# A change to a kernel

A Trainium2 kernel in raw Bass. Each change is traced through the code before it is run; then its result is given, and at the end why.

## The inputs

From the reference program:

~~~python
kernel_name = 'mk_seq_postln_d2_jaxref_r4_04b8f1'
~~~

The reference program's inputs, by name, type and shape:

~~~text
L0_attn_hidden_states: float32 [1, 2048, 512]
L0_attn_Wq: float32 [512, 512]
L0_attn_Wk: float32 [512, 512]
L0_attn_Wv: float32 [512, 512]
L0_attn_Wo: float32 [512, 512]
L0_attn_bank_weights: float32 [16, 4]
L0_attn_memories: float32 [4, 16, 32, 32]
L0_attn_memory_norms: float32 [4, 16, 32]
L0_ffn_wa: float32 [512, 16]
L0_ffn_rg: float32 [16, 512, 256]
L0_ffn_rgb: float32 [16, 256]
L0_ffn_rw1: float32 [16, 512, 256]
L0_ffn_rb1: float32 [16, 256]
L0_ffn_rw2: float32 [16, 256, 512]
L0_ffn_rb2: float32 [16, 512]
L0_ffn_sg: float32 [2, 512, 256]
L0_ffn_sgb: float32 [2, 256]
L0_ffn_sw1: float32 [2, 512, 256]
L0_ffn_sb1: float32 [2, 256]
L0_ffn_sw2: float32 [2, 256, 512]
L0_ffn_sb2: float32 [2, 512]
L1_attn_qw: float32 [512, 512]
L1_attn_qb: float32 [512]
L1_attn_kw: float32 [512, 512]
L1_attn_kb: float32 [512]
L1_attn_vw: float32 [512, 512]
L1_attn_vb: float32 [512]
L1_attn_fw1: float32 [32, 64]
L1_attn_fb1: float32 [64]
L1_attn_fw2: float32 [64, 64]
L1_attn_fb2: float32 [64]
L1_attn_ow: float32 [512, 512]
L1_attn_ob: float32 [512]
L1_ffn_gate_w: float32 [512, 64]
L1_ffn_bias: float32 [64]
L1_ffn_w_gate: float32 [64, 512, 192]
L1_ffn_w_up: float32 [64, 512, 192]
L1_ffn_w_down: float32 [64, 192, 512]
L1_ffn_ws_gate: float32 [512, 192]
L1_ffn_ws_up: float32 [512, 192]
L1_ffn_ws_down: float32 [192, 512]
~~~

## The kernel

This version passes the check below. Parts that the changes do not touch are left out, as marked.

~~~python
from contextlib import ExitStack
import numpy as np
import concourse.bass as bass
import concourse.mybir as mybir
F32 = mybir.dt.float32
F32R = mybir.dt.float32r
BF16 = mybir.dt.bfloat16
I32 = mybir.dt.int32
U32 = mybir.dt.uint32
ALU = mybir.AluOpType
ACT = mybir.ActivationFunctionType
AX = mybir.AxisListType
P = 128
T = 2048
# ... lines 15 to 22 left out
class Core:
    def __init__(self, nc, ctx, io):
        self.nc, self.ctx, self.io = nc, ctx, io
        self.sems = []
        self.s_rows = nc.alloc_semaphore(name="rows_stored")
        self.bank = [ctx.enter_context(nc.psum_tensor(f"bank{i}", [P, 512], F32)) for i in range(8)]
    def sem(self, name):
        self.sems.append(self.nc.alloc_semaphore(name=name))
        return self.sems[-1]
# ... lines 32 to 35 left out
    def sb(self, name, shape, dt=F32, ctx=None):
        return (ctx or self.ctx).enter_context(self.nc.sbuf_tensor(name, shape, dt))
# ... lines 38 to 66 left out
def ln_apply(k, vec, tile):
    return vec.tensor_scalar(k.x[:, tile, :], k.x[:, tile, :], k.mv[:, tile, 0:1], k.rstd[:, tile:tile + 1],
                             ALU.subtract, ALU.mult)
def attention0(k):
    nc, bank, io = k.nc, k.bank, k.io
    NB, G, HG, DH = 4, 4, 4, 32
    with ExitStack() as ctx:
        sb = lambda name, shape, dt=F32: k.sb("a0_" + name, shape, dt, ctx)
# ... lines 75 to 83 left out
        ones = sb("ones", [P, P])
# ... lines 85 to 98 left out
        s_zero, s_mask = k.sem("a0_mem_zeroed"), k.sem("a0_mask_made")
# ... lines 100 to 147 left out
        with nc.Block() as block:
# ... lines 149 to 166 left out
            def _(pool):
                pool.memset(ones[:, :], 1.0).then_inc(s_ones, 1)
                pool.memset(mem_hi[:, :, :].bitcast(F32), 0.0).then_inc(s_zero, 1)
                pool.memset(mem_lo[:, :, :].bitcast(F32), 0.0).then_inc(s_zero, 1)
                pool.memset(head_mask[:, :], 0.0).then_inc(s_zero, 1)
                pool.wait_ge(s_zero, 3)
# ... lines 173 to 190 left out
            def _(pe):
# ... lines 192 to 202 left out
                def query(c, m):
                    u, s = 4 * c + m, c % 2
                    if u == 0:
                        pe.wait_ge(s_nrm, 16)
                        pe.wait_ge(s_ones, 1)
                        pe.matmul(bank[7][:, 0:G * NB], ones[:, :], nrm_raw[:, :], start=True, stop=True).then_inc(s_ns, 1)
# ... lines 209 to 257 left out
            def _(act):
                def weights_hi():
# ... lines 260 to 262 left out
                    act.wait_ge(s_zero, 3)
# ... lines 264 to 294 left out
            def _(vec):
                def bank_weights():
# ... lines 297 to 299 left out
                    over = lambda a: a[:, :, :].unsqueeze(3).to_broadcast([P, G, HG, NB])
# ... lines 301 to 310 left out
                    vec.tensor_tensor(by_n(bw), by_n(bw), over(bsum), ALU.mult).then_inc(s_c, 1)
                    vec.wait_ge(s_c, 6)
                    vec.tensor_tensor(by_n(bw), by_n(bw), act_n[:, :].unsqueeze(1).unsqueeze(1).to_broadcast([P, G, HG, NB]),
                                      ALU.mult).then_inc(s_c, 1)
                def memories():
                    vec.wait_ge(s_nrm, 16)
                    vec.wait_ge(s_mask, HG)
                    vec.tensor_tensor(nrm_f[:, :, :], nrm_raw[:, :].unsqueeze(2).to_broadcast([P, G * NB, HG]),
                                      head_mask[:, :].unsqueeze(1).to_broadcast([P, G * NB, HG]), ALU.mult).then_inc(s_c, 1)
# ... lines 320 to 351 left out
                def weights(c):
# ... lines 353 to 364 left out
                    vec.tensor_tensor(w, w, bw[:, :, :, :].rearrange("p g n h -> p (g n h)").unsqueeze(1)
                                      .to_broadcast([P, TC, 64]), ALU.mult).then_inc(s_rw, 1)
                    vec.wait_ge(s_rw, 2 * c + 2)
                def read(v):
# ... lines 369 to 372 left out
                    vec.tensor_tensor(read_n[:, v % 2, :].rearrange("p (a e) -> p a e", e=DH),
                                      bank[4 + v % 2][:, :].rearrange("p (a e) -> p a e", e=DH),
                                      rw[:, c % 2, j, g * 16:g * 16 + 16].unsqueeze(2).to_broadcast([P, 16, DH]),
                                      ALU.mult).then_inc(s_rn, 1)
# ... lines 377 to 398 left out
def three_stages(eng, n, first, second, third, ahead=no_work, between=no_work, prepare=no_work, unroll=2, lead=3):
    def step(g):
        for stage, item in ((ahead, g + lead), (first, g + 1), (between, g - 1), (prepare, g + 1), (second, g), (third, g - 1)):
            if 0 <= item < n:
                stage(item // unroll, item % unroll)
    rounds = (n - lead - 1) // unroll
    for g in range(-lead, unroll + 1):
        step(g)
    with eng.Fori(1, rounds) as i:
        for q in range(unroll):
            at = lambda stage, item: stage(i + item // unroll, item % unroll)
            at(ahead, q + lead + 1)
            at(first, q + 2)
            at(between, q)
            at(prepare, q + 2)
            at(second, q + 1)
            at(third, q)
    for g in range(unroll * rounds + 1, n + 1):
        step(g)
def started(h):
    return not (isinstance(h, int) and h == 0)
E0 = 16
GRP = P
NG0 = (2 * T) // GRP + E0 - 1
NGA = NG0 + 1
U0 = 4
NH0 = NGA // U0
F0 = 256
def experts0_shared(k):
    nc, bank, io = k.nc, k.bank, k.io
    NS, FB = 2, F0 // P
    NU = NS * FB
    rt = lambda name, shape, dt=F32: k.sb("r0_" + name, shape, dt, k.moe_ctx)
    k.slot = k.sb("r0_slot", [P, 2, NT], I32, k.table_ctx)
# ... lines 433 to 439 stand in the diff
        wa_raw = sb("wa_raw", [P, KD, E0])
        sraw = sb("sraw", [P, 2, 2 * KD * F0])
        comb_aug = sb("comb_aug", [P, NT, EA])
        b2 = sraw[0:EA, 1, 0:D]
        comb_t = sraw[0:EA, 1, D:3 * D].rearrange("p (c t) -> p c t", c=2)
        w1_hi, w1_lo = sb("w1_hi", [P, NS, 2, KD, F0], F32R), sb("w1_lo", [P, NS, 2, KD, F0], F32R)
        w2_hi, w2_lo = sb("w2_hi", [P, NU, D], F32R), sb("w2_lo", [P, NU, D], F32R)
        gb, ub = sb("gb", [P, NU]), sb("ub", [P, NU])
        xt_hi, xt_lo = sb("xt_hi", [P, KD, T], F32R), sb("xt_lo", [P, KD, T], F32R)
        ge = sb("ge", [P, CH])
        hf = sb("hf", [P, 2, CH])
        h_hi, h_lo = sb("h_hi", [P, NU, CH], F32R), sb("h_lo", [P, NU, CH], F32R)
        aff = sb("aff", [P, NT, E0])
        top, arg = sb("top", [P, NT, 8]), sb("arg", [P, NT, 8], U32)
        argf = sb("argf", [P, 2, NT])
        onehot = sb("onehot", [P, 2, NT, E0])
        sel = sb("sel", [P, NT * E0], BF16)
        upper, ones = sb("upper", [P, P], BF16), sb("ones", [P, P], BF16)
        run_a, run_b = sb("run_a", [P, NT, E0]), sb("run_b", [P, NT, E0])
        tot = sb("tot", [P, NT, E0])
        cnt_i = sb("cnt_i", [P, E0], I32)
        groups, ends, start2 = sb("groups", [P, E0]), sb("ends", [P, E0]), sb("start2", [P, E0])
        ones16 = sb("ones16", [P, E0])
# ... lines 463 to 466 left out
        iota_e, iota_p, iota_g = sb("iota_e", [P, E0]), sb("iota_p", [P, P]), sb("iota_g", [P, NGA])
        tok = sb("tok", [P, NT])
        at_row = lambda a: xt_hi[:, a // 4 % 4, a % 4 * P:(a % 4 + 1) * P]
        at_col = sb("at_col", [P, 2 * NT, NGA], F32R)
# ... lines 471 to 473 left out
        gsel = sb("gsel", [P, NG0, E0])
        gef = sb("gef", [P, NG0])
        load_f, same = sb("load_f", [P, NG0]), sb("same", [P, NGA])
        part, part_e = sb("part", [P, 1]), sb("part_e", [P, 1])
# ... lines 478 to 483 left out
        s_gu, s_ge, s_h, s_hlo = k.sem("s0_gate_up"), k.sem("s0_gelu"), k.sem("s0_hidden"), k.sem("s0_hidden_split")
# ... lines 485 to 489 left out
        s_sel, s_pre, s_tab = k.sem("s0_selected"), k.sem("s0_prefix"), k.sem("s0_table")
        s_row, s_col = k.sem("s0_rows_made"), k.sem("s0_cols_made")
        s_rowfree = k.sem("s0_rows_used")
        with nc.Block() as block:
# ... lines 494 to 511 left out
            def _(pool):
# ... lines 513 to 515 left out
                pool.memset(ones[:, :], 1.0).then_inc(s_const, 1)
                pool.memset(ones16[:, :], 1.0).then_inc(s_const, 1)
                pool.memset(comb_aug[:, :, :], 1.0).then_inc(s_const, 1)
                for a, n in ((iota_e, E0), (iota_p, P), (iota_g, NGA)):
# ... lines 520 to 529 left out
            def _(pe):
                def turn(c):
# ... lines 532 to 552 left out
                def gate_up(c, u):
# ... lines 554 to 567 left out
                    mm.then_inc(s_gu, 1)
# ... lines 569 to 577 left out
                def down(c):
# ... lines 579 to 592 left out
                def prefix():
                    pe.wait_ge(s_sel, 1)
                    pe.wait_ge(s_const, 10)
                    pe.matmul(bank[0][:, 0:256], upper[:, :], sel[:, :], start=True, stop=True)
                    pe.matmul(bank[0][:, 256:512], ones[:, :], sel[:, :], start=True, stop=True).then_inc(s_pre, 1)
                def table(n):
# ... lines 599 to 601 left out
                    for a in range(n * 8, n * 8 + 8):
                        pe.matmul(bank[1][:, 0:NGA], at_row(a), at_col[:, a, :], start=(a == 0),
                                  stop=(a == 2 * NT - 1)).then_inc(s_rowfree, 1)
                turn(0)
                pe.wait_ge(s_wlo, 1)
                for c in range(NC):
                    if c + 1 < NC:
                        turn(c + 1)
# ... lines 610 to 613 left out
                gate_up(0, 0)
                gate_up(0, 1)
                prefix()
                gate_up(0, 2)
                gate_up(0, 3)
                for c in range(NC):
                    if c == 0:
                        turn_comb(0)
                    for u in range(NU):
                        if c + 1 < NC:
                            if u == 1:
                                down(c)
                                turn_comb(c + 1)
                            gate_up(c + 1, u)
# ... lines 628 to 631 left out
                down(NC - 1)
            @block.scalar
            def _(act):
# ... lines 635 to 664 left out
                for n in range(NC * NU):
# ... lines 666 to 669 left out
                    act.wait_ge(s_gu, n + 1)
# ... lines 671 to 674 left out
            def _(vec):
                done = [0]
                def step(ins):
                    ins.then_inc(s_r, 1)
                    done[0] += 1
# ... lines 680 to 684 left out
                def hidden(c, u):
# ... lines 686 to 693 left out
                    vec.scalar_tensor_tensor(hfn, up, ub[:, u:u + 1], ge[:, :], ALU.add, ALU.mult).then_inc(s_h, 1)
# ... lines 695 to 698 left out
                def residual(c):
                    if c == 0:
                        vec.wait_ge(k.s_rows, 16 * NC)
                    for i in range(4 * c, 4 * c + 4):
                        vec.wait_ge(s_dn, i + 1)
                        vec.scalar_tensor_tensor(k.x[:, i, :], k.x[:, i, :], 2.0, bank[6 + i % 2][:, :],
                                                 ALU.mult, ALU.add).then_inc(s_res, 1)
                def top2():
# ... lines 707 to 716 left out
                    step(vec.tensor_tensor(onehot[:, :, :, :].rearrange("p k t e -> p (k t) e"),
                                           iota_e[:, :].unsqueeze(1).to_broadcast([P, 2 * NT, E0]),
                                           argf[:, :, :].rearrange("p k t -> p (k t)").unsqueeze(2).to_broadcast([P, 2 * NT, E0]),
                                           ALU.is_equal))
                    sync()
                    vec.tensor_tensor(sel[:, :], onehot[:, 0, :, :].rearrange("p t e -> p (t e)"),
                                      onehot[:, 1, :, :].rearrange("p t e -> p (t e)"), ALU.add).then_inc(s_sel, 1)
# ... lines 724 to 727 left out
                    step(vec.tensor_tensor(k.weight[:, :, :], top[:, :, 0:2].rearrange("p t k -> p k t"),
                                           rsum[:, :].unsqueeze(1).to_broadcast([P, 2, NT]), ALU.mult))
                    sync()
                    step(vec.tensor_tensor(prod[:, :, :], onehot[:, :, :, :].rearrange("p k t e -> p (k t) e"),
                                           k.weight[:, :, :].rearrange("p k t -> p (k t)").unsqueeze(2).to_broadcast([P, 2 * NT, E0]),
                                           ALU.mult))
# ... lines 734 to 736 left out
                def positions():
# ... lines 738 to 748 left out
                    step(vec.tensor_scalar(cnt_i[:, :], a[:, NT - 1, :], 1 / GRP, (GRP - 1) / GRP + FLOOR, ALU.mult, ALU.add))
# ... lines 750 to 754 left out
                    step(vec.tensor_tensor_scan(ends[:, :], ones16[:, :], groups[:, :], 0.0, ALU.mult, ALU.add))
                    step(vec.tensor_tensor(prod[:, :, :].rearrange("p (k t) e -> p k (t e)", k=2),
                                           onehot[:, :, :, :].rearrange("p k t e -> p k (t e)"),
                                           flat(b).unsqueeze(1).to_broadcast([P, 2, NT * E0]), ALU.mult))
# ... lines 759 to 762 left out
                    step(vec.tensor_scalar(fl_i[:, :], posk[:, :], 1 / P, FLOOR, ALU.mult, ALU.add))
                    sync()
                    step(vec.tensor_tensor(prod[:, :, :], onehot[:, :, :, :].rearrange("p k t e -> p (k t) e"),
                                           start2[:, :].unsqueeze(1).to_broadcast([P, 2 * NT, E0]), ALU.mult))
# ... lines 767 to 769 left out
                    step(vec.scalar_tensor_tensor(pp[:, :], fl[:, :], -float(P), posk[:, :], ALU.mult, ALU.add))
# ... lines 771 to 773 left out
                    step(vec.scalar_tensor_tensor(k.slot[:, :, :].rearrange("p k t -> p (k t)"), st[:, :], float(P), pp[:, :],
                                                  ALU.mult, ALU.add))
                def columns():
                    step(vec.tensor_tensor(at_col[:, :, :], iota_g[:, :].unsqueeze(1).to_broadcast([P, 2 * NT, NGA]),
                                           st[:, :].unsqueeze(2).to_broadcast([P, 2 * NT, NGA]), ALU.is_equal))
                    sync()
                    for kk in range(2):
                        last = vec.tensor_tensor(at_col[:, kk * NT:(kk + 1) * NT, :], at_col[:, kk * NT:(kk + 1) * NT, :].bitcast(F32),
                                                 tok[:, :].unsqueeze(2).to_broadcast([P, NT, NGA]), ALU.mult)
                    last.then_inc(s_col, 1)
                def rows(n):
                    if n == 0:
                        vec.wait_ge(s_gu, NU)
                    if n >= 2:
                        vec.wait_ge(s_rowfree, 8 * (n - 1))
                    shape = [P, 4, P]
                    for a in (8 * n, 8 * n + 4):
                        vec.tensor_tensor(xt_hi[:, a // 4 % 4, 0:CH].rearrange("p (r s) -> p r s", r=4),
                                          iota_p[:, :].unsqueeze(1).to_broadcast(shape), pp[:, a:a + 4].unsqueeze(2).to_broadcast(shape),
                                          ALU.is_equal).then_inc(s_row, 1)
                def group_tables():
                    step(vec.tensor_tensor(gsel[:, :, :], iota_g[:, 0:NG0].unsqueeze(2).to_broadcast([P, NG0, E0]),
                                           ends[:, :].unsqueeze(1).to_broadcast([P, NG0, E0]), ALU.is_ge))
                    sync()
                    step(vec.tensor_reduce(gef[:, :], gsel[:, :, :], AX.X, ALU.add))
                    sync()
                    step(vec.tensor_scalar(gef[:, :], gef[:, :], float(E0 - 1), None, ALU.min))
                    step(vec.tensor_scalar(part_e[:, :], part[:, :], 32.0, -32.0, ALU.is_ge, ALU.mult))
                    sync()
                    step(vec.tensor_tensor(part_e[:, :], part[:, :], part_e[:, :], ALU.add))
# ... lines 804 to 810 stand in the diff
                split_lo(0, wa_lo[:, :, 0:E0], wa_raw[:, :, :], wa_hi[:, :, 0:E0])
                for n in range(4 * NC):
                    vec.wait_ge(s_thi, n + 1)
                    t = slice(n // 4 * CH, (n // 4 + 1) * CH)
                    vec.tensor_tensor(xt_lo[:, n % 4, t], bank[n % 2][:, :], xt_hi[:, n % 4, t], ALU.subtract).then_inc(s_tlo, 1)
                    if n in (7, 11):
                        s = (n - 7) // 4
                        split_lo(1 + s, w1_lo[:, s, :, :, :].rearrange("p a b n -> p (a b n)"), sraw[:, s, :],
                                 w1_hi[:, s, :, :, :].rearrange("p a b n -> p (a b n)"))
                top2()
                vec.wait_ge(s_b, 32)
                hidden(0, 0)
                split_lo(3, w2_lo[:, :, :].rearrange("p u n -> p (u n)"), sraw[:, 0, :], w2_hi[:, :, :].rearrange("p u n -> p (u n)"))
                hidden(0, 1)
                positions()
                hidden(0, 2)
                columns()
                hidden(0, 3)
                for c in range(NC):
                    for u in range(NU):
                        if c + 1 < NC:
                            if u == 0:
                                residual(c)
                            hidden(c + 1, u)
                        if c == 1:
                            rows(u)
                    if c == 1:
                        vec.wait_ge(s_rowfree, 2 * NT)
                        step(vec.tensor_copy(k.token_of[:, :], bank[1][:, 0:NGA]))
                    if c == 2:
                        group_tables()
                residual(NC - 1)
def experts0_routed(k):
    nc, bank, io = k.nc, k.bank, k.io
    FB = F0 // P
    U = U0
    with ExitStack() as ctx:
        two = lambda name, shape, dt=F32: [k.sb(f"e0_{name}{p}", shape, dt, ctx) for p in range(2)] * 2
        four = lambda name, shape, dt=F32: [k.sb(f"e0_{name}{p}", shape, dt, ctx) for p in range(U)]
        W1 = KD * 2 * F0
        raw = four("raw", [P, W1 + FB * D])
        w1_raw, w2_raw = [r[:, 0:W1] for r in raw], [r[:, W1:] for r in raw]
        w1_hi, w1_lo = two("w1_hi", [P, KD * 2 * F0], F32R), two("w1_lo", [P, KD * 2 * F0], F32R)
# ... lines 854 to 861 stand in the diff
        ht_hi, ht_lo = two("ht_hi", [P, FB * P], F32R), two("ht_lo", [P, FB * P], F32R)
        y = four("y", [P, D])
        each = lambda name: [k.sem(f"e0_{name}{p}") for p in range(U)]
# ... lines 865 to 871 stand in the diff
        s_ht, s_hh, s_hlo = sem("hidden_turned"), sem("hidden_hi"), sem("hidden_lo")
        s_dn, s_ysb = sem("down"), sem("results")
        nothing = lambda h, p: None
        past = lambda h, p, n: not (isinstance(h, int) and U * h + p < n)
        y_rows = k.y0.rearrange("(g p) d -> g p d", p=P)
        with nc.Block() as block:
            @block.sync
            def _(sp):
                for r in (0, 32):
                    sp.dma_start(b1_raw[r:r + E0, :], io["b1"]).then_inc(s_b1, 16)
                def store(h, p):
                    sp.wait_ge(s_ysb, U * h + p + 1)
                    sp.dma_start(y_rows[bass.ds(NH0 * p + h, 1)].rearrange("g p d -> p (g d)"), y[p][:, :]).then_inc(s_y[p], 16)
                three_stages(sp, NG0, nothing, nothing, store, unroll=U)
                for p in range(U):
                    sp.wait_ge(s_y[p], 16 * ((NG0 + U - 1 - p) // U))
            @block.gpsimd
            def _(pool):
                def rows(h, p):
                    if h:
                        pool.wait_ge(s_g[p], 16 * h)
                        pool.wait_ge(s_tps, U * (h - 1) + p + 1)
                    c = NH0 * p + h
                    pool.indirect_dma_start(xg[p][:, :], None, k.rows, bass.IndirectOffsetOnAxis(k.token_of[:, c:c + 1], 0)
                                            ).then_inc(s_g[p], 16)
                def weights(h, p):
                    if h:
                        pool.wait_ge(s_w[p], 16 * h)
                        pool.wait_ge(s_wlo, U * (h - 1) + p + 1)
                        pool.wait_ge(s_vlo, U * (h - 1) + p + 1)
                    c = NH0 * p + h
                    pool.indirect_dma_start(raw[p][:, :], None, io["w_expert0"], bass.IndirectOffsetOnAxis(k.load_of[:, c:c + 1], 0),
                                            bounds_check=E0 * P - 1, oob_is_err=False).then_inc(s_w[p], 16)
# ... lines 905 to 930 stand in the diff
            def _(pe):
                def turn(h, p):
                    pe.wait_ge(s_g[p], 16 * (h + 1))
                    if past(h, p, 2):
                        pe.wait_ge(s_tlo, U * h + p - 1)
                    for b in range(KD):
                        mm = pe.transpose(bank[p % 2][:, b * P:(b + 1) * P], xg[p][:, b * P:(b + 1) * P], k.ident[:, :])
                    mm.then_inc(s_tps, 1)
                def gate_up(h, p):
# ... lines 940 to 946 stand in the diff
                        pe.wait_ge(s_h, g - 1)
                    out = bank[2 + p % 2][:, :]
# ... lines 949 to 955 stand in the diff
                        pe.wait_ge(s_hlo, U * h + p - 1)
                    for f in range(FB):
                        mm = pe.transpose(bank[4 + p % 2][:, f * P:(f + 1) * P], hf[p][:, f * P:(f + 1) * P], k.ident[:, :])
                    mm.then_inc(s_ht, 1)
                def down(h, p):
                    g = U * h + p
                    pe.wait_ge(s_hlo, g + 1)
                    pe.wait_ge(s_vlo, g + 1)
                    if past(h, p, 2):
                        pe.wait_ge(s_ysb, g - 1)
                    for f in range(FB):
                        t, c = slice(f * P, (f + 1) * P), slice(f * D, (f + 1) * D)
# ... lines 968 to 974 stand in the diff
                    act.wait_ge(s_tps, U * h + p + 1)
                    act.activation(xt_hi[p][:, :], bank[p % 2][:, :], ACT.Copy).then_inc(s_thi, 1)
                def weights_hi(h, p):
                    g = U * h + p
                    act.wait_ge(s_w[p], 16 * (h + 1))
                    if past(h, p, 2):
                        act.wait_ge(s_gu, g - 1)
                    act.activation(w1_hi[p][:, :], w1_raw[p], ACT.Copy).then_inc(s_whi, 1)
                def hidden_hi(h, p):
                    g = U * h + p
                    act.wait_ge(s_ht, g + 1)
                    if past(h, p, 2):
                        act.wait_ge(s_dn, g - 1)
                    act.activation(ht_hi[p][:, :], bank[4 + p % 2][:, 0:FB * P], ACT.Copy).then_inc(s_hh, 1)
                def gelu(h, p):
                    g = U * h + p
                    if past(h, p, 2):
                        act.wait_ge(s_dn, g - 1)
                    act.activation(w2_hi[p][:, :], w2_raw[p], ACT.Copy).then_inc(s_vhi, 1)
                    act.wait_ge(s_gu, g + 1)
                    if past(h, p, 2):
                        act.wait_ge(s_h, g - 1)
                    act.activation(ge[p][:, :], bank[2 + p % 2][:, 0:F0], ACT.Gelu).then_inc(s_ge, 1)
                three_stages(act, NG0, turned_hi, gelu, nothing, between=hidden_hi, prepare=weights_hi, unroll=U)
            @block.vector
# ... lines 1000 to 1006 stand in the diff
                vec.tensor_tensor(b1[lo_rows, :], b1_raw[lo_rows, :], b1_hi[lo_rows, :], ALU.subtract).then_inc(s_b1lo, 1)
                def weights_lo(h, p):
                    vec.wait_ge(s_whi, U * h + p + 1)
                    vec.tensor_tensor(w1_lo[p][:, :], w1_raw[p], w1_hi[p][:, :], ALU.subtract).then_inc(s_wlo, 1)
                def turned_lo(h, p):
                    vec.wait_ge(s_thi, U * h + p + 1)
                    vec.tensor_tensor(xt_lo[p][:, :], bank[p % 2][:, :], xt_hi[p][:, :], ALU.subtract).then_inc(s_tlo, 1)
                def hidden_lo(h, p):
                    vec.wait_ge(s_hh, U * h + p + 1)
                    vec.tensor_tensor(ht_lo[p][:, :], bank[4 + p % 2][:, 0:FB * P], ht_hi[p][:, :], ALU.subtract).then_inc(s_hlo, 1)
                def hidden(h, p):
                    g = U * h + p
                    vec.wait_ge(s_ge, g + 1)
                    if past(h, p, 2):
                        vec.wait_ge(s_ht, g - 1)
                    vec.tensor_tensor(hf[p][:, :], ge[p][:, :], bank[2 + p % 2][:, F0:2 * F0], ALU.mult).then_inc(s_h, 1)
                def results(h, p):
                    g = U * h + p
                    vec.wait_ge(s_dn, g + 1)
                    if past(h, p, U):
                        vec.wait_ge(s_y[p], 16 * h)
                    vec.tensor_copy(y[p][:, :], bank[6 + p % 2][:, :]).then_inc(s_ysb, 1)
                three_stages(vec, NG0, turned_lo, hidden, results, between=hidden_lo, prepare=weights_lo, unroll=U)
# ... lines 1030 to 1032 left out
def attention1(k):
    with ExitStack() as ctx:
        xt = tuple(k.sb("a1_xt_" + n, [P, KD, T], F32R, ctx) for n in ("hi", "lo"))
        sb = lambda name, shape, dt=F32: k.sb("a1_" + name, shape, dt, ctx)
# ... lines 1037 to 1044 left out
def attention1_keys(k, xt, w):
# ... lines 1046 to 1049 left out
    with ExitStack() as ctx:
        sb = lambda name, shape, dt=F32: k.sb("k1_" + name, shape, dt, ctx)
# ... lines 1052 to 1072 left out
        sem = lambda n: k.sem("k1_" + n)
        s_kw, s_vw, s_fw, s_kb, s_vb, s_fb = (sem(n) for n in ("kw_loaded", "vw_loaded", "fw1_loaded", "kb_loaded", "vb_loaded", "fb1_loaded"))
        s_zero, s_whi, s_wlo = sem("zeroed"), sem("weight_hi"), sem("weight_split")
# ... lines 1076 to 1088 left out
        def schedule(turn=idle, keys=idle, tile=idle, before_tile=idle, after_tile=idle, combine=idle, rstd=idle, normalise=idle):
            for c in range(3):
# ... lines 1091 to 1094 left out
                if c < 2:
                    turn(2 * c)
                    turn(2 * c + 1)
            keys(0)
            keys(1)
            for i in range(NT):
# ... lines 1101 to 1104 left out
                if i + 4 < NT:
                    turn(i + 4)
# ... lines 1107 to 1117 left out
        with nc.Block() as block:
            @block.sync
            def _(sp):
# ... lines 1121 to 1128 left out
                sp.wait_ge(s_zero, 13)
# ... lines 1130 to 1139 left out
            def _(pool):
# ... lines 1141 to 1146 left out
                pool.memset(fw1_hi[:, :].bitcast(F32), 0.0).then_inc(s_zero, 1)
                pool.memset(fw1_lo[:, :].bitcast(F32), 0.0).then_inc(s_zero, 1)
                pool.memset(part[:, :], 0.0).then_inc(s_zero, 1)
                pool.memset(rest[:, :], 0.0).then_inc(s_zero, 1)
                pool.memset(ones_f[:, :], 1.0).then_inc(s_zero, 1)
                pool.memset(vf[:, :], 1.0).then_inc(s_zero, 1)
                pool.memset(kv[:, :, :], 0.0).then_inc(s_zero, 1)
                pool.memset(vsum[:, :], 0.0).then_inc(s_zero, 1)
                pool.wait_ge(s_zero, 8)
                pool.memset(part[0:1, :], 1.0).then_inc(s_zero, 1)
                pool.memset(rest[0:2, :], 1.0).then_inc(s_zero, 1)
                pool.wait_ge(s_zero, 10)
                pool.memset(rest[0:1, :], 0.0).then_inc(s_zero, 1)
                pool.memset(w["fw2"][:, :], 0.0).then_inc(s_zero, 1)
                pool.memset(w["fw2_t"][:, :], 0.0).then_inc(s_zero, 1)
# ... lines 1162 to 1181 left out
            def _(pe):
                def turn(n):
# ... lines 1184 to 1240 left out
                schedule(turn, keys, tile, after_tile=sums)
            @block.scalar
            def _(act):
# ... lines 1244 to 1246 left out
                def turn(n):
# ... lines 1248 to 1282 left out
                schedule(turn, keys, tile, before_tile=tile_end)
            @block.vector
            def _(vec):
# ... lines 1286 to 1288 left out
                def feature_weights():
                    vec.wait_ge(s_fw, 64)
                    vec.wait_ge(s_zero, 11)
# ... lines 1292 to 1304 left out
                    vec.tensor_scalar(fb_lo[:, :], fb_lo[:, :], rest[:, 0:1], None, ALU.mult).then_inc(s_c, 1)
                    vec.wait_ge(s_c, 7)
                    for h in range(4):
                        last = vec.scalar_tensor_tensor(fb_hl[:, h, :], fb_hi[:, :], part[:, 0:1], fb_lo[:, :], ALU.mult, ALU.add)
                    last.then_inc(s_wlo, 1)
                def turn(n):
# ... lines 1311 to 1343 left out
                def combine(i):
                    xi, y = k.x[:, i, :], landing(i)
                    vec.wait_ge(gathered(i), 32 * users_before(i))
                    vec.scalar_tensor_tensor(xi, y[:, 0, :], k.weight[:, 0, i:i + 1], xi, ALU.mult, ALU.add).then_inc(s_first, 1)
                    vec.wait_ge(s_first, i + 1)
                    vec.scalar_tensor_tensor(xi, y[:, 1, :], k.weight[:, 1, i:i + 1], xi, ALU.mult, ALU.add).then_inc(s_used, 1)
# ... lines 1350 to 1355 left out
                schedule(turn, keys, tile, combine=combine, normalise=normalise)
# ... lines 1357 to 1369 left out
def attention1_queries(k, xt, w):
# ... lines 1371 to 1377 left out
    with ExitStack() as ctx:
        sb = lambda name, shape, dt=F32: k.sb("q1_" + name, shape, dt, ctx)
        raw, fw2, fw2_t, fb2 = w["raw"], w["fw2"], w["fw2_t"], w["fb2"]
        kv, vsum, qb, fb1 = w["kv"], w["vsum"], w["qb"], w["fb1"]
        b_vec, b_cols, ones = sb("b_vec", [P, 1]), sb("b_cols", [P, P]), sb("ones", [P, P])
# ... lines 1383 to 1394 left out
        sem = lambda n: k.sem("q1_" + n)
        s_qw, s_small, s_ow, s_obl = w["s_qw"], w["s_small"], sem("ow_loaded"), sem("ob_loaded")
        s_zero, s_ps, s_b, s_kv2, s_m = (sem(n) for n in ("zeroed", "memory_products", "bias_made", "kv2_made", "memory"))
# ... lines 1398 to 1406 left out
        def schedule(query, features, features_hi, numerator, turn, project):
            query(0)
            for u in range(NU + KD + 1):
# ... lines 1410 to 1416 left out
                work = {1: ((numerator, i),), 2: ((numerator, i + 1), (turn, i)),
                        3: ((project, i), (turn, i + 1)), 0: ((project, i - 1),)}[u % KD]
                for stage, tile in work:
                    if tile >= 0:
                        stage(tile)
        with nc.Block() as block:
# ... lines 1423 to 1432 left out
            def _(pool):
                pool.memset(ones[:, :], 1.0).then_inc(s_zero, 1)
                pool.memset(kv2[:, :, :], 0.0).then_inc(s_zero, 1)
# ... lines 1436 to 1450 left out
            def _(pe):
# ... lines 1452 to 1484 left out
                def turn(i):
# ... lines 1486 to 1502 left out
                def memory_in():
                    pe.wait_ge(s_small, 16 * 9)
                    pe.wait_ge(s_zero, 2)
                    pe.matmul(bank[6][:, HV:HV + 2], fw2[:, :], ones[:, 0:2], start=True, stop=True).then_inc(s_ps, 1)
                    for a in range(2):
                        pe.matmul(bank[4 + a][:, 0:HV], ones[:, :], vsum[:, a * HV:(a + 1) * HV], start=True, stop=True).then_inc(s_ps, 1)
# ... lines 1509 to 1520 left out
                schedule(query_and_memory, features, lambda u: None, numerator, turn, project)
            @block.scalar
            def _(act):
# ... lines 1524 to 1542 left out
                def turn(i):
# ... lines 1544 to 1554 left out
                schedule(query, features, features_hi, numerator, turn, lambda i: None)
            @block.vector
            def _(vec):
                def memory_sums():
# ... lines 1559 to 1561 left out
                    vec.tensor_scalar(b_cols[:, :], ones[:, :], b_vec[:, 0:1], None, ALU.mult).then_inc(s_b, 1)
                    pairs = lambda t, c: t.rearrange("p (q v) -> p q v", v=VA)[:, :, c]
                    for a in range(2):
                        for h in range(2):
                            r, c = slice(h * FM, (h + 1) * FM), slice(h * (DH1 + 1), (h + 1) * (DH1 + 1))
                            vec.tensor_scalar(kv2[r, 4 * a:4 * a + 4, c], pairs(bank[4 + a][r, 0:HV], c), b_vec[r, 0:1], None,
                                              ALU.mult).then_inc(s_kv2p, 1)
# ... lines 1569 to 1584 left out
                def query(u):
                    if u == 0:
                        vec.wait_ge(s_zero, 2)
# ... lines 1588 to 1601 left out
                def divide(i):
# ... lines 1603 to 1619 left out
                    vec.tensor_tensor(attn[:, s, :].rearrange("p (h e) -> p h e", e=DH1), nh[:, :, 0:DH1],
                                      den[:, s, :].unsqueeze(2).to_broadcast([P, H1, DH1]), ALU.mult).then_inc(s_at, 1)
# ... lines 1622 to 1646 left out
def experts1_shared(k):
    nc, bank, io = k.nc, k.bank, k.io
    EG = E1 // G1
    rt = lambda name, shape, dt=F32: k.sb("r1_" + name, shape, dt, k.moe_ctx)
    k.token_of = rt("token_of", [CAP, E1], I32)
    k.target_of = rt("target_of", [CAP, E1], I32)
    k.s_sums0, k.s_sums1 = k.sem("e1_first_sums_begun"), k.sem("e1_second_sums_begun")
    k.w1_first = rt("w1_first", [P, KD, 2 * F1])
    with ExitStack() as before:
        xt_hi, xt_lo = (k.sb("s1_xt_" + n, [P, KD, T], F32R, before) for n in ("hi", "lo"))
    k.w1_early = [k.w1_first] + [rt(f"w1_early{p}", [P, KD, 2 * F1]) for p in range(1, 7)]
    k.w2_early = [rt(f"w2_early{q}", [P, 3, D]) for q in range(3)]
    k.xg_early = [rt(f"xg_early{p}", [CAP, D + E1]) for p in range(4)]
    rt("early_rest", [P, 2 * KD * T - 9 * KD * 2 * F1 - 4 * (D + E1)])
# ... lines 1661 to 1663 left out
    with ExitStack() as ctx:
        sb = lambda name, shape, dt=F32: k.sb("s1_" + name, shape, dt, ctx)
# ... lines 1666 to 1689 left out
        sel = sb("sel", [P, NT * E1], BF16)
        upper, ones = sb("upper", [P, P], BF16), sb("ones", [P, P], BF16)
# ... lines 1692 to 1699 left out
        sem = lambda n: k.sem("s1_" + n)
# ... lines 1701 to 1704 left out
        s_gu, s_act, s_h, s_hh, s_hlo = sem("gate_up"), sem("gate_up_read"), sem("hidden"), sem("hidden_hi"), sem("hidden_split")
        s_dn, s_ys, s_res = sem("down"), sem("down_copied"), sem("residual")
        s_const, s_r = sem("constants"), sem("route_chain")
        s_sel, s_pre = sem("selected"), sem("prefix")
# ... lines 1709 to 1715 left out
        def schedule(gate_up, down, ahead=0):
            gate_up(0)
            gate_up(1)
            for c in range(NC):
                if ahead and c + 1 < NC:
                    gate_up(2 * c + 2)
                down(c)
                for u in range(2 * c + 2 + ahead, min(2 * c + 4, NU)):
                    gate_up(u)
        with nc.Block() as block:
            @block.sync
            def _(sp):
# ... lines 1728 to 1737 left out
                for c in range(NC):
                    sp.dma_start(k.sums[1][0:T, :].rearrange("(c j p) d -> c p j d", p=P, j=TC)[c],
                                 zeros.unsqueeze(1).to_broadcast([P, TC, D])).then_inc(k.s_sums1, 16)
# ... lines 1741 to 1749 left out
                sp.wait_ge(s_gu, NU)
# ... lines 1751 to 1757 left out
            def _(pool):
# ... lines 1759 to 1761 left out
                pool.memset(ones[:, :], 1.0).then_inc(s_const, 1)
# ... lines 1763 to 1774 left out
                def gate_up(u):
# ... lines 1776 to 1778 left out
                    pool.tensor_tensor(hf[:, u % 2, :], si[:, :], up[:, :], ALU.mult).then_inc(s_h, 1)
# ... lines 1780 to 1783 left out
                def down(c):
# ... lines 1785 to 1791 left out
                schedule(gate_up, down)
                pool.wait_ge(s_gu, NU)
# ... lines 1794 to 1799 left out
            def _(pe):
                def turn(c):
# ... lines 1802 to 1822 left out
                def gate_up(u):
# ... lines 1824 to 1835 left out
                    mm.then_inc(s_gu, 1)
                def down(c):
# ... lines 1838 to 1854 left out
                def prefix():
                    pe.wait_ge(s_sel, 1)
                    pe.wait_ge(s_const, 7)
                    for a in range(2):
                        pe.matmul(bank[a][:, :], upper[:, :], sel[:, a * CH:(a + 1) * CH], start=True, stop=False)
                        for d in range(1, 8 * a + 8):
                            first, last = max(8 * a, d), 8 * a + 8
                            mm = pe.matmul(bank[a][:, (first - 8 * a) * E1:], ones[:, :], sel[:, (first - d) * E1:(last - d) * E1],
# ... lines 1863 to 1872 left out
                turn(0)
                pe.wait_ge(s_wlo, 1)
                for c in range(NC):
                    if c + 1 < NC:
                        turn(c + 1)
# ... lines 1878 to 1881 left out
                schedule(gate_up, down, ahead=1)
            @block.scalar
            def _(act):
# ... lines 1885 to 1907 left out
                def gate_up(u):
                    act.wait_ge(s_gu, u + 1)
# ... lines 1910 to 1917 left out
                def down(c):
# ... lines 1919 to 1925 left out
                schedule(gate_up, down)
            @block.vector
            def _(vec):
                done = [0]
                def step(ins):
                    ins.then_inc(s_r, 1)
                    done[0] += 1
# ... lines 1933 to 1937 left out
                def choose():
                    vec.wait_ge(s_b, 16)
                    vec.wait_ge(s_sc, 2)
                    step(vec.tensor_tensor(biased[:, :, :], scores[:, :, :], bias[:, :].unsqueeze(1).to_broadcast([P, NT, E1]), ALU.add))
# ... lines 1942 to 1972 left out
                    step(vec.tensor_scalar(group_mark[:, :, :], group_mark[:, :, :], BIG, -BIG, ALU.is_lt, ALU.mult))
                    sync()
                    step(vec.tensor_tensor(biased[:, :, :].rearrange("p t (g e) -> p t g e", g=G1),
                                           biased[:, :, :].rearrange("p t (g e) -> p t g e", g=G1),
                                           group_mark[:, :, :].unsqueeze(3).to_broadcast([P, NT, G1, EG]), ALU.add))
# ... lines 1978 to 1986 left out
                    with nc.allow_low_precision("counts of 0 or 1"):
                        vec.tensor_scalar(sel[:, :], work[:, 0:NT * E1], BIG, None, ALU.is_ge).then_inc(s_sel, 1)
                    vec.wait_ge(s_const, 7)
                    step(vec.scalar_tensor_tensor(code[:, :, :], chosen, BIG, codes[:, :].unsqueeze(1).to_broadcast([P, NT, E1]),
                                                  ALU.is_ge, ALU.mult))
                    step(vec.scalar_tensor_tensor(share[:, :, :], chosen, BIG, scores[:, :, :], ALU.is_ge, ALU.mult))
# ... lines 1993 to 1999 left out
                    step(vec.tensor_scalar(wsum[:, :], wsum[:, :], ROUTED_SCALE, None, ALU.mult))
                    sync()
                    vec.tensor_tensor(share[:, :, :], share[:, :, :], wsum[:, :].unsqueeze(2).to_broadcast([P, NT, E1]),
                                      ALU.mult).then_inc(s_share, 1)
                    vec.wait_ge(k.s_sums1, 16 * (NC + 2))
                    shape = [P, NT, K1, E1]
                    step(vec.tensor_tensor(at_col[:, :, :, :], codes[:, :].unsqueeze(1).unsqueeze(1).to_broadcast(shape),
                                           code_top[:, :, 0:K1].unsqueeze(3).to_broadcast(shape), ALU.is_equal))
# ... lines 2008 to 2010 left out
                    vec.tensor_tensor(flat_col, flat_col.bitcast(F32), tok[:, :].unsqueeze(2).to_broadcast(wide), ALU.mult).then_inc(s_col, 1)
# ... lines 2012 to 2022 left out
                def table():
                    shape = [P, K1, CAP]
                    for i in range(NT):
                        if i >= NR:
                            vec.wait_ge(s_used, i - NR + 1)
                        vec.tensor_tensor(at_row[i % NR][:, :, :], iota_c[:, :].unsqueeze(1).to_broadcast(shape),
                                          posk[:, i, :].unsqueeze(2).to_broadcast(shape), ALU.is_equal).then_inc(s_row, 1)
                    vec.wait_ge(s_used, NT)
                    held = bank[7][0:CAP, 0:E1]
                    vec.tensor_scalar(unused[:, :], held, 0.0, spare_row[:, 0:1], ALU.is_equal, ALU.mult).then_inc(s_unused, 1)
# ... lines 2033 to 2053 left out
def experts1_routed(k):
    nc, bank, io = k.nc, k.bank, k.io
    with ExitStack() as ctx:
        U, NX = 8, 4
        two = lambda name, shape, dt=F32: [k.sb(f"e1_{name}{p}", shape, dt, ctx) for p in range(2)] * (U // 2)
        four = lambda name, shape, dt=F32: [k.sb(f"e1_{name}{p}", shape, dt, ctx) for p in range(NX)] * (U // NX)
        w1_raw = k.w1_early + [k.sb(f"e1_w1_raw{p}", [P, KD, 2 * F1], F32, ctx) for p in range(7, U)]
        w1_hi, w1_lo = two("w1_hi", [P, KD, 2 * F1], F32R), two("w1_lo", [P, KD, 2 * F1], F32R)
        pairs = lambda name, n, dt=F32: [a for a in [k.sb(f"e1_{name}{q}", [P, 3, D], dt, ctx) for q in range(n)] for _ in range(2)] * (U // 2 // n)
        w2_hi, w2_lo = pairs("w2_hi", 2, F32R), pairs("w2_lo", 2, F32R)
        w2_raw = [a for a in k.w2_early + [k.sb("e1_w2_raw3", [P, 3, D], F32, ctx)] for _ in range(2)]
        mine = lambda p: slice(2 * (p % 2), 2 + p % 2)
        xg = k.xg_early + [k.sb(f"e1_xg{p}", [CAP, D + E1], F32, ctx) for p in range(4, U)]
        xt_hi, xt_lo = two("xt_hi", [P, KD * CAP], F32R), two("xt_lo", [P, KD * CAP], F32R)
        weight = four("weight", [CAP, 1])
# ... lines 2069 to 2072 left out
        y = four("y", [CAP, D])
        sem = lambda n: k.sem("e1_" + n)
# ... lines 2075 to 2077 left out
        s_zero, s_wt = sem("hidden_zeroed"), sem("weights_kept")
        gathered = lambda h, p: 16 * (h + 1)
        s_y = [sem(f"results_added{a}") for a in range(2)]
        s_whi, s_wlo, s_vhi, s_vlo = sem("gate_up_hi"), sem("gate_up_lo"), sem("down_hi"), sem("down_lo")
        s_tps, s_thi, s_tlo = sem("turned"), sem("turned_hi"), sem("turned_lo")
        s_gu, s_si, s_h = sem("gate_up"), sem("silu"), sem("hidden")
        s_ht, s_hh, s_hlo = sem("hidden_turned"), sem("hidden_hi"), sem("hidden_lo")
        s_dn, s_ysb = sem("down"), sem("results")
# ... lines 2086 to 2088 left out
        with nc.Block() as block:
            @block.sync
            def _(sp):
# ... lines 2092 to 2104 left out
                three_stages(sp, E1, nothing, nothing, nothing, ahead=load, unroll=U, lead=6)
            @block.gpsimd
            def _(pool):
                for p in range(2):
                    pool.memset(hf[p][:, other(p)], 0.0).then_inc(s_zero, 1)
# ... lines 2110 to 2134 left out
            def _(pe):
                def turn(h, p):
# ... lines 2137 to 2142 left out
                def gate_up(h, p):
# ... lines 2144 to 2152 left out
                    mm.then_inc(s_gu, 1)
                def turn_hidden(h, p):
                    if not past(h, p, 1):
                        pe.wait_ge(s_zero, 2)
# ... lines 2157 to 2162 left out
                def down(h, p):
# ... lines 2164 to 2173 left out
                three_stages(pe, E1, turn, gate_up, down, between=turn_hidden, unroll=U)
            @block.scalar
            def _(act):
# ... lines 2177 to 2181 left out
                def weights_hi(h, p):
                    e = U * h + p
                    act.wait_ge(s_w[p], 16 * (h + 1))
                    if past(h, p, 2):
                        act.wait_ge(s_gu, e - 1)
# ... lines 2187 to 2193 left out
                def silu(h, p):
# ... lines 2195 to 2199 left out
                    act.wait_ge(s_gu, e + 1)
# ... lines 2201 to 2211 left out
                three_stages(act, E1, turned_hi, silu, results, between=hidden_hi, prepare=weights_hi, unroll=U)
            @block.vector
            def _(vec):
# ... lines 2215 to 2228 left out
                def hidden(h, p):
# ... lines 2230 to 2233 left out
                    vec.tensor_tensor(hf[p][:, own(p)], si[p][:, :], bank[2 + p % 2][0:CAP, F1:2 * F1], ALU.mult).then_inc(s_h, 1)
                    vec.wait_ge(s_vhi, e + 1)
                    vec.tensor_tensor(w2_lo[p][:, mine(p), :], w2_raw[p][:, mine(p), :], w2_hi[p][:, mine(p), :], ALU.subtract).then_inc(s_vlo, 1)
                three_stages(vec, E1, turned_lo, hidden, nothing, between=hidden_lo, prepare=weights_lo, unroll=U)
def combine1(k):
# ... lines 2239 to 2241 left out
    with ExitStack() as ctx:
        other = k.sb("c1_other", [P, NT, D], F32, ctx)
# ... lines 2244 to 2281 left out
def two_layers(nc, io):
    with ExitStack() as ctx:
        k = Core(nc, ctx, io)
        k.rows = nc.dram_tensor("rows", (T, D), F32, kind="Internal").ap()
        k.y0 = nc.dram_tensor("results0", (NG0 * GRP, D), F32, kind="Internal").ap()
# ... lines 2287 to 2301 left out
def layouts(inputs):
# ... lines 2303 to 2308 left out
    names = {
# ... lines 2310 to 2315 left out
        "b1": np.concatenate([l0("rgb"), l0("rb1")], 1),
# ... lines 2317 to 2340 left out
~~~

## The check

Each version is built for the chip and then run in the instruction-level simulator with its race detector on. The run must end, and the outputs must be finite and agree with the reference within bounds. A version can fail by a data race, a semaphore race, a deadlock, NaN or inf, wrong values, a read of memory that it has not written, or a refusal by the build. The simulator fills memory that was never written with NaN and refuses most reads of bytes that still belong to an earlier tile.

## Change 1, to the kernel above

~~~diff
--- before.py
+++ after.py
@@ -433,7 +433,7 @@
     k.weight = k.sb("r0_weight", [P, 2, NT], F32, k.table_ctx)
     k.token_of = rt("token_of", [P, NGA], I32)
     k.load_of = rt("load_of", [P, NGA], I32)
-    k.expert_here = rt("expert_here", [P, NG0])
+    k.expert_here = rt("expert_here", [P, NGA], F32R)
     EA = E0 + NS
     with ExitStack() as ctx:
         sb = lambda name, shape, dt=F32: k.sb("s0_" + name, shape, dt, ctx)
@@ -804,7 +804,7 @@
                     step(vec.tensor_scalar(load_f[:, :], gef[:, :], float(P), part[:, 0:1], ALU.mult, ALU.add))
                     step(vec.tensor_tensor(same[:, 1:NG0], gef[:, 1:NG0], gef[:, 0:NG0 - 1], ALU.is_equal))
                     sync()
-                    step(vec.tensor_scalar(k.expert_here[:, :], gef[:, :], part_e[:, 0:1], None, ALU.is_equal))
+                    step(vec.tensor_scalar(k.expert_here[:, 0:NG0], gef[:, :], part_e[:, 0:1], None, ALU.is_equal))
                     step(vec.memset(same[:, :].rearrange("p (a b) -> p a b", b=NH0)[:, :, 0:1], 0.0))
                     sync()
                     step(vec.scalar_tensor_tensor(k.load_of[:, 0:NG0], same[:, 0:NG0], float(E0 * P), load_f[:, :], ALU.mult, ALU.add))
@@ -854,8 +854,6 @@
         w2_hi, w2_lo = two("w2_hi", [P, FB * D], F32R), two("w2_lo", [P, FB * D], F32R)
         b1_raw, b1_hi = k.sb("e0_b1_raw", [P, 2 * F0], F32, ctx), k.sb("e0_b1_hi", [P, 2 * F0], F32R, ctx)
         b1 = k.sb("e0_b1", [P, 2 * F0], F32R, ctx)
-        ones = k.sb("e0_ones", [P, P], F32, ctx)
-        sel = four("sel", [P, P], F32R)
         xg = four("xg", [P, D])
         xt_hi, xt_lo = two("xt_hi", [P, KD * P], F32R), two("xt_lo", [P, KD * P], F32R)
         ge, hf = two("ge", [P, F0]), two("hf", [P, F0])
@@ -865,7 +863,6 @@
         sem = lambda n: k.sem("e0_" + n)
         s_w, s_g, s_y = each("weights_loaded"), each("rows_gathered"), each("results_stored")
         s_b1, s_zero, s_b1hi, s_b1lo = sem("bias_loaded"), sem("constants"), sem("bias_hi"), sem("bias_lo")
-        s_sel = sem("expert_rows")
         s_whi, s_wlo, s_vhi, s_vlo = sem("gate_up_hi"), sem("gate_up_lo"), sem("down_hi"), sem("down_lo")
         s_tps, s_thi, s_tlo = sem("turned"), sem("turned_hi"), sem("turned_lo")
         s_gu, s_ge, s_h = sem("gate_up"), sem("gelu"), sem("hidden")
@@ -905,26 +902,16 @@
                 def down_lo(h, p):
                     pool.wait_ge(s_vhi, U * h + p + 1)
                     pool.tensor_tensor(w2_lo[p][:, :], w2_raw[p], w2_hi[p][:, :].bitcast(F32), ALU.subtract).then_inc(s_vlo, 1)
-                def select(h, p):
-                    if h:
-                        pool.wait_ge(s_gu, U * (h - 1) + p + 1)
-                    c = NH0 * p + h
-                    pool.tensor_scalar(sel[p][:, :], ones[:, :], k.expert_here[:, c:c + 1], None, ALU.mult).then_inc(s_sel, 1)
                 weights(0, 0)
                 rows(0, 0)
                 pool.memset(b1[:, :].bitcast(F32), 0.0).then_inc(s_zero, 1)
-                pool.memset(ones[:, :], 1.0).then_inc(s_zero, 1)
-                pool.wait_ge(s_zero, 2)
-                select(0, 0)
                 for p in range(1, U):
                     weights(0, p)
                     rows(0, p)
-                    select(0, p)
                 for g in range(U, NG0 + U):
                     if g < NG0:
                         rows(g // U, g % U)
-                        select(g // U, g % U)
-                    down_lo(g // U - 1, g % U)
+                        down_lo(g // U - 1, g % U)
                     if g < NG0:
                         weights(g // U, g % U)
             @block.tensor
@@ -940,7 +927,6 @@
                     g = U * h + p
                     if not past(h, p, 1):
                         pe.wait_ge(s_b1lo, 1)
-                    pe.wait_ge(s_sel, g + 1)
                     pe.wait_ge(s_wlo, g + 1)
                     pe.wait_ge(s_tlo, g + 1)
                     if past(h, p, 2):
@@ -949,7 +935,7 @@
                     for b in range(KD):
                         t, c = slice(b * P, (b + 1) * P), slice(b * 2 * F0, (b + 1) * 2 * F0)
                         mm3(pe, out, xt_hi[p][:, t], xt_lo[p][:, t], w1_hi[p][:, c], w1_lo[p][:, c], b == 0, False)
-                    pe.matmul(out, sel[p][:, :], b1[:, :], start=False, stop=True).then_inc(s_gu, 1)
+                    pe.matmul(out, k.expert_here[:, NH0 * p + h:NH0 * p + h + 1].to_broadcast([P, P]), b1[:, :], start=False, stop=True).then_inc(s_gu, 1)
                 def turn_hidden(h, p):
                     pe.wait_ge(s_h, U * h + p + 1)
                     if past(h, p, 2):
@@ -968,7 +954,10 @@
                         mm = mm3(pe, bank[6 + p % 2][:, :], ht_hi[p][:, t], ht_lo[p][:, t], w2_hi[p][:, c], w2_lo[p][:, c],
                                  f == 0, f == FB - 1)
                     mm.then_inc(s_dn, 1)
-                three_stages(pe, NG0, turn, gate_up, down, between=turn_hidden, unroll=U)
+                for g in range(-1, NG0 + 1):
+                    for stage, item in ((turn, g + 1), (turn_hidden, g - 1), (gate_up, g), (down, g - 1)):
+                        if 0 <= item < NG0:
+                            stage(item // U, item % U)
             @block.scalar
             def _(act):
                 def turned_hi(h, p):
@@ -1000,7 +989,7 @@
             def _(vec):
                 lo_rows = slice(32, 32 + E0)
                 vec.wait_ge(s_b1, 32)
-                vec.wait_ge(s_zero, 2)
+                vec.wait_ge(s_zero, 1)
                 vec.tensor_copy(b1[0:E0, :], b1_raw[0:E0, :]).then_inc(s_b1hi, 1)
                 vec.tensor_copy(b1_hi[lo_rows, :], b1_raw[lo_rows, :]).then_inc(s_b1hi, 1)
                 vec.wait_ge(s_b1hi, 2)
~~~

### Trace

**Step 1. The hunks, in order.**
- Line 433: `k.expert_here` goes from F32 `[P, NG0]` to F32R `[P, NGA]`.
- Line 804: the write to it is limited to columns `0:NG0`.
- Line 854: the buffers `ones` and the four `sel` tiles are removed.
- Line 865: the semaphore `s_sel` is removed.
- Line 905 (pool): `select` and its calls go, the memset of `ones` goes, and `pool.wait_ge(s_zero, 2)` goes. `down_lo(g // U - 1, g % U)` moves four columns to the right, into `if g < NG0:`.
- Line 940: the PE wait on `s_sel` is removed.
- Line 949: the stationary operand of the bias matmul becomes one column of `k.expert_here`, broadcast to `[P, P]`.
- Line 968: the PE's `three_stages` becomes a Python loop.
- Line 1000: the vector wait on `s_zero` goes from 2 to 1.

**Step 2. Shape and coverage of `k.expert_here`.** Constants: NG0 = 4096/128 + 15 = 47, NGA = 48, U = 4, NH0 = 12. The PE reads column `NH0 * p + h`. For g = 0 that is column 0; for g = 22 (h = 5, p = 2) it is 29; for g = 46 (h = 11, p = 2) it is 35. The largest column comes from p = 3, h = 10 (g = 43 is in fact h = 10, p = 3): 46. Column 47 would need g = 47, which lies outside `0 <= item < NG0`. Is any unwritten column read? No: `k.expert_here[:, 0:NG0]` writes 0 to 46, with `gef` of 47 columns as its input, so the shapes agree.

**Step 3. Values under the new form.** `part_e` is `part` for partitions below 32 and `part - 32` from 32 up. For expert e, rows e and e + 32 hold 1. Rows 64 and above have `part_e` of at least 32, while `gef` is at most 15, so they hold 0. The matmul then gives `b1[e] + b1[e+32]` on every output row, that is high plus low part. The old `sel` was `ones` times that same column, so the broadcast carries the same matrix. The values 0 and 1 are exact in F32R, and the writer's output is declared F32R, as is `at_col` in the same phase.

**Step 4. Legality and ordering of the broadcast operand.** Dim 0 still steps one row over 128 partitions, which is the condition the Trainium skill's SBUF page sets; the second dimension is an element step of 0 along the partition. The tensor engine page mentions column steps from -1,023 to 1,024 for fast weight load, a range holding 0. It states no separate rule for a zero-step F32R stationary operand, so a small doubt over the builder stays open. For ordering, the writer is the vector engine in the `experts0_shared` block and the reader is the PE in a later block. In the printed code `k.token_of` and `k.load_of` cross the same boundary from vector to pool with no semaphore, while the lines that define the block's end are not printed. No overwrite of the table by the routed block appears.

**Step 5. `s_zero` and `b1`.** The only remaining increment is `pool.memset(b1[:, :].bitcast(F32), 0.0).then_inc(s_zero, 1)`. The vector waits for 1 before it writes `b1[0:E0, :]`. The final `b1` write carries `s_b1lo`, and the PE waits for `s_b1lo` at 1 in the first `gate_up`. The count matches.

**Step 6. The unrolled PE loop.** At g = -1: `turn(0)`. At g = 0: `turn(1)`, `gate_up(0)`. At g = 1: `turn(2)`, `turn_hidden(0)`, `gate_up(1)`, `down(0)`. At g = 47: `turn_hidden(46)`, `down(46)`. The old order in `step` was first, between, second, third, which is the same. Every h is now an integer, and `past(h, p, 2)` gives False only for items 0 and 1, so the waits have the values they had.

**Step 7. Waits that left with `select`.** It held the pool at `s_gu` for `U * (h - 1) + p + 1`. Does another pool write lean on it? `rows` protects `xg[p]` with `s_tps`. `weights` protects `raw[p]` with `s_wlo` and `s_vlo`. `down_lo` overwrites `w2_lo[p]`, shared by items two apart; it waits for `s_vhi`, and the scalar engine issues that copy only after `act.wait_ge(s_dn, g - 1)`, so `down` of item g - 2 has finished. Each write keeps its own guard.

**Step 8. The moved `down_lo`.** The loop is `for g in range(U, NG0 + U)`, g = 4 to 50. Before, every g ran `down_lo(g // U - 1, g % U)`, item g - 4, so items 0 to 46. Now it stands under `if g < NG0:`, so g runs 4 to 46.
- g = 4: `down_lo(0, 0)`, item 0, `s_vlo` becomes 1.
- g = 25: `down_lo(5, 1)`, item 21, `s_vlo` becomes 22.
- g = 46: `down_lo(10, 2)`, item 42, `s_vlo` becomes 43.
- g = 47 to 50: both conditions are false and nothing is issued.

Does anything else raise `s_vlo`? The pool loop before this issues only `weights` and `rows`; the scalar stages raise `s_vhi` and the vector stages raise `s_wlo`, `s_tlo`, `s_hlo`, `s_h` and `s_ysb`. No printed line besides `down_lo` carries `s_vlo`.

**Step 9. Who waits for the missing counts.** PE `down(h, p)` has `pe.wait_ge(s_vlo, g + 1)`. Item 42 needs 43, which arrives. Item 43 (h = 10, p = 3) needs 44, which never arrives. The PE stops there, in its loop trip g = 44, after `gate_up(44)`. Vector `results(43)` then waits for `s_dn` at 44, and sync `store(43)` waits for `s_ysb` at 44. The block cannot end.

**Step 10. Earlier faults on the way.** The pool's own waits `pool.wait_ge(s_vlo, U * (h - 1) + p + 1)` in `weights` need item g - 4 at trip g, which `down_lo` has just issued, so the first 43 items proceed. Space shrinks by five 512-byte tiles per partition against 4 bytes of growth.

**Step 11. Weighing.** The stall at `down` of item 43 is certain on every schedule: `s_vlo` stops at 43 against a wait for 44. The only competitor is a refusal of the zero-step stationary operand by the build, which nothing printed supports. The forecast is a hang in the routed experts of layer 0.

Verdict before the run: it deadlocks (chance of passing: 2 in 100).

### Result

The version deadlocked.

~~~text
DeadlockException: Deadlock detected!
simulate(): machine quiescent with 6 timeline(s) still parked — deadlock:
  The program has branches, so an instruction said to be still to come may never run.
  Core 0: PE is stuck at I-5750 (EventSemaphore, just before kernel.py:39): e0_down_lo (Sem194) is 43 and must be >= 44. Everything found on this core that adds to it has run; PL I-4187 (TensorTensor, kernel.py:904) is the last in program order.
  Core 0: ACT is stuck at I-6035 (Activation, kernel.py:965): e0_turned (Sem195) is 46 and must be >= 47. PE I-5762 (Matmult, kernel.py:924) would add 1, but comes 11 instructions after I-5750, where PE is stuck.
  Core 0: PL is stuck at I-6283 (EventSemaphore, just before kernel.py:33): barrier_Pool_Activation_PE_DVE_SP_gather (Sem96) is 0 and must be >= 4. SP I-6280 (Drain) would add 1, but comes 7 instructions after I-3597, where SP is stuck; 31 more instructions would add to it.
  Core 0: SP is stuck at I-3597 (DMACopy, kernel.py:881): e0_results (Sem205) is 43 and must be >= 44. DVE I-6243 (TensorCopy, kernel.py:1017) would add 1, but comes 1 instruction after I-6242, where DVE is stuck; 3 more instructions would add to it.
  Core 0: DVE is stuck at I-6242 (EventSemaphore, just before kernel.py:1017): e0_down (Sem204) is 43 and must be >= 44. PE I-5756 (Matmult, kernel.py:41) would add 1, but comes 6 instructions after I-5750, where PE is stuck; 3 more instructions would add to it.
~~~

## Trying a fix

Step 8 found this fault and step 9 its stall: `down_lo` stands under `if g < NG0:`, so `e0_down_lo` ends at 43 while the PE needs 44 for item 43. The results and down counts of 43 follow from it. The repair must issue items 43 to 46 again, by moving that call back out of the condition.

~~~diff
--- before.py
+++ after.py
@@ -912,5 +912,5 @@
                     if g < NG0:
                         rows(g // U, g % U)
-                        down_lo(g // U - 1, g % U)
+                    down_lo(g // U - 1, g % U)
                     if g < NG0:
                         weights(g // U, g % U)
~~~

With the call outside the condition, trips 4 to 50 issue items 0 to 46, so `s_vlo` reaches 47 and every `down` finds its count. The order inside a trip stays rows, `down_lo`, weights. The first run reached item 43 with the broadcast `k.expert_here` operand built and executed. What remains open is the final comparison and layer 1, which the deadlock hid; steps 3 and 7 speak for both values and guards. Chance of passing: 93 in 100.

The patched version passed the check.

The run confirms the cure: with `down_lo` back outside `if g < NG0:`, every `down` got its count, and the later comparison and layer 1 passed too. It was not run on a chip. The patch restores the indentation of the first kernel and adds no wait; the removal of `select` and the broadcast operand stay, so nothing that the change set out to do is given up. The printed lines show no second place to mend.

## Why change 1 failed

The deciding rule is in the code: a wait for a count needs that many increments on its semaphore. Before the change, `down_lo` stood outside `if g < NG0:`, so the four drain trips of `for g in range(U, NG0 + U)` still raised `s_vlo` for the last four items. A chip would be harmed too, since the Trainium skill's page on debugging hangs lists unsatisfiable semaphore waits as a cause (not run on one).

The trace in hindsight. The forecast was right. Steps 8 and 9 decided it, and both hold: the shortfall in `s_vlo` and the place where the PE meets it.

Step 4 left one doubt, the zero-step F32R stationary operand, and rested the order between blocks on two tables that cross the same boundary without a semaphore, since the lines that define the block's end are not printed. This version was built, and the patched version, which differs from it only in the indentation, passed. So the checker accepts the operand, its values and that order. A chip run of the operand is not shown.

To carry over. When a call that raises a semaphore moves under a bound in a lagging pipeline loop, count its calls over the drain trips as well (here g = 47 to 50) and compare the total with the largest wait on that semaphore.
